# A change to a kernel

A Trainium2 kernel in raw Bass for eight cores. Each change is traced through the code before it is run; then its result is given, and at the end why.

## The inputs

From the reference program:

~~~python
kernel_name = 'mk_seq_postln_d2_jaxref_r8_812db2'
~~~

The reference program's inputs, by name, type and shape, before any split over the cores:

~~~text
L0_attn_x: float32 [4, 512, 512]
L0_attn_wq: float32 [512, 4096]
L0_attn_wk: float32 [512, 1024]
L0_attn_wv: float32 [512, 1024]
L0_attn_wo: float32 [4096, 512]
L0_ffn_w12: float32 [1024, 512]
L0_ffn_b12: float32 [1024]
L0_ffn_w3: float32 [512, 512]
L0_ffn_b3: float32 [512]
L1_attn_w_attn: float32 [512, 1536]
L1_attn_b_attn: float32 [1536]
L1_attn_w_proj: float32 [512, 512]
L1_attn_b_proj: float32 [512]
L1_ffn_w12: float32 [1024, 512]
L1_ffn_b12: float32 [1024]
L1_ffn_w3: float32 [512, 512]
L1_ffn_b3: float32 [512]
~~~

## The kernel

This version passes the check below. Parts that the changes do not touch are left out, as marked.

~~~python
import numpy as np
import concourse.bass as bass
from concourse import mybir
from contextlib import ExitStack
P = 128
CORES = 8
BATCH, SEQ, HID = 4, 512, 512
SHARE = CORES // BATCH
TT = SEQ // P
HC = HID // P
GROUPS, QH, HD = 8, 4, 128
L0_SCALE = float(HD) ** -0.5
# ... lines 13 to 27 left out
for _g in range(2, GROUPS):
# ... lines 29 to 33 left out
SLOPES = ((2.0 ** (-2.0 ** (-(np.log2(H1) - 3)))) ** np.arange(1, H1 + 1, dtype=np.float32)).astype(np.float32)
# ... lines 35 to 37 left out
def build(nc, x, xT, weights, b12, b12_rows, battn, bias_rows, rope, mask0, rel, ident, headscale, out):
# ... lines 39 to 41 left out
    with ctx:
        def sb(name, shape, dt=f32):
            return ctx.enter_context(nc.sbuf_tensor(name, shape, dt))
        def sem(name):
            return ctx.enter_context(nc.semaphore(name))
# ... lines 47 to 60 left out
        work = sb("work", [P, 5, 512])
# ... lines 62 to 83 left out
        cos_t, sin_t = tables[:, 0:SEQ], tables[:, SEQ:2 * SEQ]
        mask_t = tables[:, 2 * SEQ:3 * SEQ].rearrange("p (a k) -> p a k", a=2)
        bv_row, q_raw = tables[:, 0:HID], tables[:, HID:HID + OWN]
        work_all = work[:, :, :].rearrange("p a k -> p (a k)")
# ... lines 88 to 99 left out
        bank = [ctx.enter_context(nc.psum_tensor(f"bank{i}", [P, 512], f32)) for i in range(8)]
        A, S, T, O = bank[0:2], bank[2:4], bank[4:6], bank[6:8]
        SC, PJ = bank[0:3], bank[3]
        s_ident = sem("identity_loaded")
        s_rope = sem("rotary_and_mask_loaded")
        s_const = sem("constants_loaded")
        s_rel = sem("distances_loaded")
        s_hb = sem("halved_bias_ready")
        s_x = sem("x_loaded")
        s_xraw = [sem(f"x_transposed_loaded{c}") for c in range(HC)]
        s_x0_h = sem("x_transposed_high_done")
        s_x0 = sem("x_transposed_ready")
        s_stage = [sem(f"stage_full{i}") for i in range(2)]
        s_high = sem("weights_high_done")
        s_high0 = sem("first_weights_high_done")
        s_split = [sem(f"weights_split{i}") for i in range(2)]
        s_bias = sem("bias_row_loaded")
        s_bv = sem("value_bias_row_loaded")
        s_biased = sem("residual_biased")
        s_store = sem("out_stored")
        s_ln = sem("layernorm_done")
        s_tr = sem("xT_bank_full")
# ... lines 122 to 136 stand in the diff
        s_q = sem("q_ready")
        s_vT = sem("vT_copied")
        s_v_h = sem("v_high_done")
        s_v = sem("v_ready")
        s_masked = sem("scores_masked")
        s_exp = sem("exp_done")
        s_recip = sem("reciprocals_ready")
        s_p = sem("probs_ready")
        s_pT_h = sem("pT_high_done")
        s_pT = sem("pT_ready")
        s_aT_h = sem("aT_high_done")
        s_aT = sem("aT_ready")
        s_wo_last = sem("last_out_bank_full")
        s_whole = sem("last_out_added")
        s_up = sem("ffn_up_bank_full")
        s_tanh = sem("ffn_tanh_done")
        s_g = sem("gated_done")
        s_g_h = sem("gated_high_done")
        s_gT = sem("gated_ready")
        s_down = sem("ffn_down_bank_full")
        s_added = sem("ffn_down_added")
# ... lines 158 to 194 left out
        LAST = GROUPS - 1
# ... lines 196 to 205 left out
        def after(eng, s, count):
            if count > 0:
                eng.wait_ge(s, count)
# ... lines 209 to 240 left out
        def _(sp):
            def load_half(name, i):
                m = LOAD_NO[name]
                cols = LOADS[m][2] // 2
                after(sp, s_split[i], m)
# ... lines 246 to 249 left out
            def load_bias(k, used):
                after(sp, s_biased, used)
                sp.dma_start(bias_t[:, :], bias_rows[k]).then_inc(s_bias, 16)
            def stack(c):
                def move(dst, src, r):
                    for i, part in enumerate(src):
                        to, rows = slice(PR * i, PR * (i + 1)), slice(PR * r, PR * (r + 1))
                        sp.dma_start(word(dst[to, r]), word(part[rows, :, :])).then_inc(s1_stack[c % 2][r], 16)
                k_h1, k_l1 = k1[c % 2]
                sp.wait_ge(s1_k, c + 1)
                after(sp, s1_s, CU * (c - 1))
                keys = k_stack[c % 2].rearrange("p r (a k) -> p r a k", a=2)
                ahead = 1 if c < 2 else PAIRS
                for r in range(ahead):
                    move(keys, (k_h1, k_l1, k_h1), r)
                sp.wait_ge(s1_q, 2 * c + 2)
                for r in range(PAIRS):
                    move(q_stack[c % 2], (q1_h, q1_h, q1_l), r)
                    if r + ahead < PAIRS:
                        move(keys, (k_h1, k_l1, k_h1), r + ahead)
# ... lines 270 to 278 left out
            for dst, src in ((cos_t, rope[0]), (sin_t, rope[1]), (mask_t, mask0)):
                sp.dma_start(dst, src).then_inc(s_rope, 16)
# ... lines 281 to 284 left out
            for dst, src in ((headscale_t[:, :, :], headscale), (battn_t[:, :], battn), (b12_t[:, :], b12)):
                sp.dma_start(dst, src).then_inc(s_const, 16)
# ... lines 287 to 290 left out
            sp.wait_ge(s_masked, 16 * GROUPS)
# ... lines 292 to 295 left out
            stack(0)
            load("proj1")
            load_bias(2, 6)
            stack(1)
            load("up1b")
            stack(2)
            load("down1")
            stack(3)
# ... lines 304 to 310 left out
        def _(pool):
            def split(name):
                m = LOAD_NO[name]
                for i in range(2):
                    key, part, src = split_parts(name, i)
                    pool.wait_ge(s_stage[i], 16 * m + 16)
                    pool.sem_inc(s_seen["pool"], 1)
                    nc.gpsimd.tensor_copy(w_h[key][:, part], src).then_inc(s_high, 1)
                    pool.wait_ge(s_high, 2 * (m - EARLY) + i + 1)
                    nc.gpsimd.tensor_tensor(w_l[key][:, part], src, word(w_h[key][:, part]), ALU.subtract) \
                        .then_inc(s_split[i], 1)
            def add_bias(k, transposed, tiles):
                pool.wait_ge(s_bias, 16 * k + 16)
                pool.wait_ge(s_tr, transposed)
                for t in tiles:
                    nc.gpsimd.tensor_tensor(xn[:, t, :], xn[:, t, :], bias_t[:, :], ALU.add).then_inc(s_biased, 1)
            def add_own_bias(i):
# ... lines 328 to 330 left out
                nc.gpsimd.tensor_tensor(xn[:, t, :], xn[:, t, :], bias_t[:, :], ALU.add).then_inc(s_biased, 1)
            for name, _, _ in LOADS[EARLY:LOAD_NO["query1"]]:
                if name[0] in "kqo" and name[-1] in "234567" and len(name) <= 3:
                    g = int(name[-1]) - 2
                    if name[0] == "k":
                        pool.wait_ge(s_a[0], 3 * g + 2)
                    elif name[0] == "q":
                        pool.wait_ge(s_a[1], 3 * g + 3)
                    else:
                        pool.wait_ge(s_o[1], 4 * g + 4)
                elif name in ("up0a", "up0b"):
                    pool.wait_ge(s_a[1], 3 * (LAST - (name == "up0a")) + 3)
                elif name == "down0":
                    pool.wait_ge(s_o[1], 4 * (LAST - 1) + 4)
                elif name == "key1":
                    pool.wait_ge(s_a[0], 3 * LAST + 2)
# ... lines 347 to 364 left out
            for i, t in enumerate(OWN_TILES):
                pool.wait_ge(s2_tr, 2 * i + 2)
                nc.gpsimd.tensor_tensor(xn[:, t, :], xn[:, t, :], bias_t[:, :], ALU.add).then_inc(s_biased, 1)
        def three(out_ap, ah, al, bh, bl, first=True, last=True, skip=False):
            nc.tensor.matmul(out_ap, ah, bh, start=first, stop=False, skip_group_check=skip)
            nc.tensor.matmul(out_ap, ah, bl, start=False, stop=False, skip_group_check=skip)
            return nc.tensor.matmul(out_ap, al, bh, start=False, stop=last, skip_group_check=skip)
        def project(out_ap, name, width, col, moving, each=None, chunks=range(HC)):
            key, off = slot_of(name)
            for c in chunks:
                if each:
                    each(c)
                a = off + c * width + col
                last = three(out_ap, w_h[key][:, a:a + P], w_l[key][:, a:a + P],
                             moving(xT_h, c), moving(xT_l, c), c == 0, c == HC - 1)
            return last
        def all_tokens(part, c):
            return part[:, c, :]
        def own_tokens(part, c):
            return part[:, c, :].rearrange("p (y a s) -> p y a s", y=2, a=4)[:, :, 0:4:3, :]
        def down(out_ap, name, lo, chunks=range(4)):
            key, _ = slot_of(name)
            for c in chunks:
                last = three(out_ap, aT_h[:, c, lo:lo + P], aT_l[:, c, lo:lo + P],
                             w_h[key][:, c * 512:(c + 1) * 512], w_l[key][:, c * 512:(c + 1) * 512],
                             c == 0, c == 3)
            return last
# ... lines 392 to 397 stand in the diff
            def weights_ready(name):
                for i in range(2):
                    pe.wait_ge(s_split[i], LOAD_NO[name] + 1)
            def transpose_x(ev):
                ln, tiles, _ = TRANSPOSES[ev]
                after(pe, s_xT, 2 * ev)
                for i, t in enumerate(tiles):
                    pe.wait_ge(s_ln, LN_DONE[ln] + i + 1)
                    for c in range(HC):
                        at = (c % 2) * 256 + i * P
                        last = nc.tensor.transpose(T[c // 2][:, at:at + P], xn[:, t, c * P:(c + 1) * P], ident_t[:, :])
                        if i == 1 and c % 2:
                            last.then_inc(s_tr, 1)
            def xT_chunk(ev):
                def each(c):
                    if c % 2 == 0:
                        pe.wait_ge(s_xT, 2 * ev + c // 2 + 1)
                return each
            def project_early(out_ap, name, width, moving, ev):
                w, _ = slot_of(name)
                for c in range(HC):
                    if c % 2 == 0:
                        pe.wait_ge(s_tr_h, 2 * ev + c // 2 + 1)
                    a = slice(c * width, c * width + P)
                    nc.tensor.matmul(out_ap, w_h[w][:, a], moving(xT_h, c), start=c == 0, stop=False)
                    nc.tensor.matmul(out_ap, w_l[w][:, a], moving(xT_h, c), start=False, stop=False)
                for c in range(HC):
                    xT_chunk(ev)(c)
                    nc.tensor.matmul(out_ap, w_h[w][:, c * width:c * width + P], moving(xT_l, c), start=False,
                                     stop=c == HC - 1)
            def l0_step(n):
                front, back = n < GROUPS, n > 0
                n1, p, pb = n - 1, n % 2, (n - 1) % 2
                def x_chunk(c):
                    pe.wait_ge(s_x0, c + 1)
                    pe.wait_ge(s_split[c // 2], 1)
                def q_chunk(c):
                    pe.wait_ge(s_split[c // 2], 2)
# ... lines 436 to 452 stand in the diff
                    pe.wait_ge(s_q, 4 * n + h + 1)
                    if h == 0:
                        pe.wait_ge(s_k, n + 1)
                    for i in range(TT):
                        if i % 2 == 0:
                            after(pe, s_s_free[i // 2], 4 * n + h)
                        lo = P if i == 0 else 0
                        k0 = (i - 1) * P + lo
                        last = three(S[i // 2][:, (i % 2) * 256 + lo:(i % 2) * 256 + 256],
                                     q_h[:, h % 2, i * P:(i + 1) * P], q_l[:, h % 2, i * P:(i + 1) * P],
                                     k_h[:, p, k0:(i + 1) * P], k_l[:, p, k0:(i + 1) * P])
                        if i % 2 == 1:
                            last.then_inc(s_s[i // 2], 1)
                def transposes(n, h):
                    if n == 0 and h == 0:
                        pe.wait_ge(s_ident, 16)
                    pe.wait_ge(s_p, 4 * n + h + 1)
                    for b in range(2):
                        after(pe, s_t_free[b], (5 * n + h + (h > 0)) if b == 0 else (4 * n + h))
                        for k, (i, j) in enumerate(T_BLOCKS[b]):
# ... lines 473 to 476 left out
                def v_transposes():
                    pe.wait_ge(s_vT, n + 1)
                    after(pe, s_t_free[0], 5 * n + 1)
                    for t in range(TT):
                        last = nc.tensor.transpose(T[0][:, t * P:(t + 1) * P], work[:, 4, t * P:(t + 1) * P],
                                                   ident_t[:, :])
                    last.then_inc(s_t[0], 1)
                def pv(n, h):
# ... lines 485 to 488 left out
                    after(pe, s_o_free[b], 4 * n + h // 2)
# ... lines 490 to 493 left out
                                     pT_h[:, h % 2, seg], pT_l[:, h % 2, seg], j == 0, j == 3, skip=True)
                    last.then_inc(s_o[b], 1)
                def wo_tile(t):
                    b = t % 2
                    if t == 0:
                        weights_ready(f"o{n1}")
                        pe.wait_ge(s_aT, 4 * n1 + 3)
                    after(pe, s_o_free[b], 4 * n1 + 2 + t // 2)
                    if t == 0:
                        down(O[b][:, :], f"o{n1}", 0, range(3))
                        pe.wait_ge(s_aT, 4 * n1 + 4)
                        down(O[b][:, :], f"o{n1}", 0, (3,)).then_inc(s_o[b], 1)
                    else:
                        down(O[b][:, :], f"o{n1}", t * P).then_inc(s_o[b], 1)
                def wo_last(t, chunks):
                    for c in chunks:
                        if t == 0:
                            pe.wait_ge(s_aT, 4 * n1 + c + 1)
                        last = down(bank[t][:, :], f"o{n1}", t * P, (c,))
                    if chunks[-1] == HC - 1:
                        last.then_inc(s_wo_last, 1)
# ... lines 515 to 529 stand in the diff
                    q(n, 0)
                if back:
                    transposes(n1, 3)
                    if not front:
                        wo_chunk(0)
                    pv(n1, 2)
                if front and n != 1:
                    v(n)
                if front:
                    q(n, 1)
                if back:
                    if not front:
                        wo_chunk(1)
                    pv(n1, 3)
                if front:
                    scores(0)
                    q(n, 2)
                if back and not front:
                    wo_chunk(2)
                    wo_chunk(3)
                    for t in HALF_TILES[1]:
                        wo_last(t, range(QH))
                elif back:
                    wo_tile(0)
                if front:
                    scores(1)
                    if not back:
                        q(n, 3)
                    transposes(n, 0)
                    if not back:
                        k(1)
                if back and front:
                    wo_tile(1)
                if front:
                    if back:
                        q(n, 3)
                    v_transposes()
                    scores(2)
                    if not back:
                        q(1, 0)
                if back and front:
                    wo_tile(2)
                if front:
                    transposes(n, 1)
                if back and n < LAST:
                    wo_tile(3)
                if front:
# ... lines 577 to 579 left out
                if front:
                    pv(n, 0)
                    if not back:
                        v(1)
                    transposes(n, 2)
            def ffn_up(f, ms):
# ... lines 586 to 588 left out
                for m in ms:
# ... lines 590 to 592 left out
                    after(pe, s_g, 4 * (f - 1) + m + 1)
# ... lines 594 to 598 left out
            def ffn_down(f, chunks):
# ... lines 600 to 602 left out
                after(pe, s_added, f)
# ... lines 604 to 627 left out
            def l1_keys(c, chunks):
                if chunks[0] == 0:
                    pe.wait_ge(s1_qraw, c)
                    after(pe, s1_aT, c - 2)
# ... lines 632 to 645 left out
            def l1_scores(u):
# ... lines 647 to 652 left out
                after(pe, s1_masked, u - 2)
# ... lines 654 to 658 left out
            def l1_transposes(u):
                pe.wait_ge(s1_exp, u + 1)
                after(pe, s1_pT[u % 2], u // 2)
# ... lines 662 to 667 left out
            def l1_pv(u):
# ... lines 669 to 672 left out
                if g == 0 or u == group_end(g - 1):
                    after(pe, s1_nat, g - 1)
# ... lines 675 to 722 left out
            def own_up(i, half, parts=(0, 1)):
# ... lines 724 to 728 left out
                after(pe, s2_add, (half + 1) * i)
# ... lines 730 to 759 left out
            for n in range(GROUPS + 1):
# ... lines 761 to 814 left out
            own_up(0, 1, (1,))
            own_up(1, 0)
            own_gated_transposes(0, 0)
            own_gated_transposes(0, 1)
            own_up(1, 1)
            own_down(0, range(2))
            own_gated_transposes(1, 0)
            own_down(0, range(2, HC))
            own_gated_transposes(1, 1)
            own_down(1, range(HC))
        @block.scalar
        def _(act):
            def copy(dst, src):
                return nc.scalar.activation(dst, src, ACT.Copy)
            def transpose_x(ev):
                lo = TRANSPOSES[ev][2]
                for b in range(2):
                    act.wait_ge(s_tr, 2 * ev + b + 1)
                    copy(xT_h[:, 2 * b:2 * b + 2, lo:lo + 256], T[b][:, :].rearrange("p (c s) -> p c s", c=2)) \
                        .then_inc(s_tr_h, 1)
# ... lines 835 to 858 stand in the diff
                        act.wait_ge(s_masked, 16 * n + 4 * h + i + 1)
                        col = (h % 2) * 4 + i
                        nc.scalar.activation(probs[:, h % 2, i, lo:256], probs[:, h % 2, i, lo:256], ACT.Exp,
                                             bias=negmax[:, col:col + 1], scale=-1.0,
                                             accum_out=sums[:, col:col + 1]).then_inc(s_exp, 1)
                def scale_probs(h):
                    act.wait_ge(s_recip, 4 * n + h + 1)
                    c0 = (h % 2) * 4
                    for i in range(TT):
                        pr = probs[:, h % 2, i, P if i == 0 else 0:256]
                        last = nc.scalar.activation(pr, pr, ACT.Copy, scale=recips[:, c0 + i:c0 + i + 1])
                    last.then_inc(s_p, 1)
                def pT_high(n, h):
                    for b in range(2):
                        act.wait_ge(s_t[b], (5 * n + 1 + h + (h > 0)) if b == 0 else (4 * n + h + 1))
                        w = len(T_BLOCKS[b]) * P
                        copy(pT_h[:, h % 2, b * 512:b * 512 + w], T[b][:, 0:w]).then_inc(s_pT_h, 1)
                def v_high():
                    act.wait_ge(s_t[0], 5 * n + 2)
                    copy(v_hl[:, p, 0, :, :], T[0][:, :].rearrange("p (t d) -> p t d", d=P)).then_inc(s_v_h, 1)
                def aT_high(n, h):
# ... lines 880 to 892 stand in the diff
                if back:
# ... lines 894 to 923 stand in the diff
                act.wait_ge(s_up, 4 * f + m + 1)
                after(act, s_g, 4 * f + m - 1)
                nc.scalar.activation(work[:, m % 2, 0:256], bank[m][:, 0:256], ACT.Tanh, scale=0.5,
                                     bias=hb12_t[:, m:m + 1]).then_inc(s_tanh, 1)
            def gated_high(f, m):
                lo = FFNS[f][1]
                act.wait_ge(s_g, 4 * f + m + 1)
                copy(aT_h[:, m, lo:lo + 256], work[:, 2 + m % 2, 0:256]).then_inc(s_g_h, 1)
            def gather_own(i):
                act.wait_ge(s_tr, 2 * (2 + i) + 2)
                t = OWN_TILES[i]
                copy(xn[64:P, t, :], xn[64:P, t + 1, :]).then_inc(s1_own, 1)
            def l1_k_high(c):
                for r in range(PAIRS):
                    after(act, s1_stack[c % 2][r], 96 * (c // 2))
                act.wait_ge(s1_kproj, c + 1)
                nc.scalar.activation(k1[c % 2][0], K_BANK[c][:, :].rearrange("p (a k) -> p a k", a=2), ACT.Identity,
                                     bias=battn_t[:, CH + c:CH + c + 1]).then_inc(s1_kh, 1)
            def l1_q_raw(c):
                act.wait_ge(s1_qproj, c + 1)
                after(act, s1_q, 2 * c)
                nc.scalar.activation(q_raw, Q_BANK1[c][:, 0:OWN], ACT.Identity,
                                     bias=battn_t[:, c:c + 1]).then_inc(s1_qraw, 1)
            def l1_q_high(c):
                for r in range(PAIRS):
                    after(act, s1_stack[(c - 1) % 2][r], 96 * ((c + 1) // 2))
# ... lines 950 to 961 left out
            def l1_pT(u):
                act.wait_ge(s1_t, u + 1)
                after(act, s1_pv, u - 2)
                copy(pT1[:, u % 3, :], T[0][:, :]).then_inc(s1_pT[0], 1)
            def l1_aT_high(c):
                act.wait_ge(s1_natT, c + 1)
                copy(aT_h[:, c, 0:OWN], PJ[:, OWN:2 * OWN]).then_inc(s1_aT_h, 1)
            def l1_last_aT_high(i):
                act.wait_ge(s1_natT, CH + i)
                copy(aT_h[:, CH - 1, i * P:(i + 1) * P], LAST_OUT_BANK[i][:, 0:P]).then_inc(s1_aT_h, 1)
            def own_xT_high(i):
                for b in range(2):
                    act.wait_ge(s2_tr, 2 * i + b + 1)
                    copy(xT_h[:, 2 * b:2 * b + 2, i * P:(i + 1) * P],
# ... lines 976 to 980 left out
            def own_gated_high(i, half):
                act.wait_ge(s2_gtr, 2 * i + half + 1)
                copy(aT_h[:, 2 * half:2 * half + 2, i * P:(i + 1) * P],
                     GT_BANK[i][half][:, 0:256].rearrange("p (c s) -> p c s", c=2)).then_inc(s2_g_h, 1)
            def first_weights_high(name, i):
                key, part, src = split_parts(name, i)
                act.wait_ge(s_stage[i], 16 * LOAD_NO[name] + 16)
                copy(w_h[key][:, part], src).then_inc(s_high0, 1)
            def x_high(c):
                act.wait_ge(s_xraw[c], 16)
                copy(xT_h[:, c, :], x_raw[:, c, :]).then_inc(s_x0_h, 1)
# ... lines 992 to 997 left out
            for n in range(GROUPS + 1):
# ... lines 999 to 1047 left out
            own_gated_high(0, 1)
            own_tanh(1, 0)
            own_gated_high(1, 0)
            own_tanh(1, 1)
            own_gated_high(1, 1)
        @block.vector
        def _(dve):
            count = [0]
            def link(ins):
                count[0] += 1
                ins.then_inc(c_dve, 1)
                dve.wait_ge(c_dve, count[0])
            def low(dst, src, high):
                return nc.vector.tensor_tensor(dst, src, word(high), ALU.subtract)
            def transpose_x(ev):
                lo = TRANSPOSES[ev][2]
                for b in range(2):
                    dve.wait_ge(s_tr_h, 2 * ev + b + 1)
                    low(xT_l[:, 2 * b:2 * b + 2, lo:lo + 256], T[b][:, :].rearrange("p (c s) -> p c s", c=2),
                        xT_h[:, 2 * b:2 * b + 2, lo:lo + 256]).then_inc(s_xT, 1)
            def l0_step(n):
# ... lines 1069 to 1088 stand in the diff
                        q = (item - 1) % 2
                        low(q_l[:, q, :], rot, q_h[:, q, :]).then_inc(s_q, 1)
                def mask(h):
                    for i in range(TT):
                        lo = P if i == 0 else 0
                        col = (h % 2) * 4 + i
                        if i % 2 == 0:
                            dve.wait_ge(s_s[i // 2], 4 * n + h + 1)
                            dve.sem_inc(s_seen["dve"], 1)
                        nc.vector.tensor_tensor_reduce(
                            out=probs[:, h % 2, i, lo:256], in0=S[i // 2][:, (i % 2) * 256 + lo:(i % 2) * 256 + 256],
                            in1=mask_t[:, i % 2, lo:256], scale=-L0_SCALE, scalar=BIG, op0=ALU.add, op1=ALU.min,
                            accum_out=negmax[:, col:col + 1]).then_inc(s_masked, 1)
                        if i % 2 == 1:
                            dve.wait_ge(s_masked, 16 * n + 4 * h + i + 1)
                            dve.sem_inc(s_s_free[i // 2], 1)
                def invert_sums(h):
                    c0 = (h % 2) * 4
                    dve.wait_ge(s_exp, 16 * n + 4 * h + 4)
                    nc.vector.reciprocal(recips[:, c0:c0 + 4], sums[:, c0:c0 + 4]).then_inc(s_recip, 1)
                def pT_low(n, h):
# ... lines 1110 to 1115 left out
                    dve.sem_inc(s_pT, 1)
                def v_low():
                    dve.wait_ge(s_v_h, n + 1)
                    low(v_hl[:, p, 1, :, :], T[0][:, :].rearrange("p (t d) -> p t d", d=P),
                        v_hl[:, p, 0, :, :]).then_inc(s_v, 1)
                    dve.wait_ge(s_v, n + 1)
                    dve.sem_inc(s_t_free[0], 1)
                def aT_low(n, h):
                    dve.wait_ge(s_aT_h, 4 * n + h + 1)
                    low(aT_l[:, h, :], O[h % 2][:, :], aT_h[:, h, :]).then_inc(s_aT, 1)
                    dve.wait_ge(s_aT, 4 * n + h + 1)
                    dve.sem_inc(s_o_free[h % 2], 1)
                def accumulate(t):
                    if n1 == 0 and t == 0:
                        dve.wait_ge(s_x, 16)
                    if n1 == LAST:
                        dve.wait_ge(s_wo_last, t + 1)
                        nc.vector.tensor_tensor(xn[:, t, :], bank[t][:, :], xn[:, t, :], ALU.add).then_inc(s_whole, 1)
                        return
                    dve.wait_ge(s_o[t % 2], 4 * n1 + 3 + t // 2)
                    nc.vector.tensor_tensor(xn[:, t, :], O[t % 2][:, :], xn[:, t, :], ALU.add) \
# ... lines 1137 to 1145 stand in the diff
                    pT_low(n1, 3)
                if front:
                    rot_low(n, 1)
                if back:
# ... lines 1150 to 1160 stand in the diff
                    rot_low(n, 3)
                    pT_low(n, 0)
                if back:
                    accumulate(0)
                if front:
                    invert_sums(1)
                if back:
                    accumulate(1)
                if front:
                    rotate(n, 4)
                    v_low()
                    rot_low(n, 4)
                    mask(2)
                    invert_sums(2)
                else:
                    dve.wait_ge(s_whole, 2)
                    layernorm(0)
                if back:
                    accumulate(2)
                if front:
                    pT_low(n, 1)
                if back and n != LAST:
                    accumulate(3)
                if front:
                    mask(3)
# ... lines 1186 to 1189 left out
                if front:
                    invert_sums(3)
                    if n == 0:
                        rot_low(1, 0)
                    aT_low(n, 0)
                    pT_low(n, 2)
            def ln_tile_stats(k, t):
                link(nc.vector.bn_stats(stats[:, k, :], xn[:, t, :]))
                link(nc.vector.bn_aggr(meanvar[:, k, :], stats[:, k, :]))
# ... lines 1199 to 1203 left out
            def ln_rsqrt(ln, steps):
                cols = slice(ln_slot(ln, 0), ln_slot(ln, 0) + len(LN_TILES[ln]))
                var, y, z = (newton[:, k, cols] for k in range(3))
                for step in steps:
                    if step == 0:
                        link(nc.vector.tensor_scalar(var, meanvar[:, cols, 1], EPS, None, ALU.add))
                        link(nc.vector.tensor_scalar(y.bitcast(i32), var.bitcast(i32), 1, None, ALU.logical_shift_right))
                        link(nc.vector.tensor_scalar(y.bitcast(i32), y.bitcast(i32), -1.0, RSQRT_MAGIC, ALU.mult, ALU.add))
                    else:
                        link(nc.vector.tensor_tensor(z, y, y, ALU.mult))
                        link(nc.vector.scalar_tensor_tensor(z, z, -0.5, var, ALU.mult, ALU.mult))
                        link(nc.vector.scalar_tensor_tensor(y, z, 1.5, y, ALU.add, ALU.mult))
            def ln_apply(ln):
                for i, t in enumerate(LN_TILES[ln]):
                    k = ln_slot(ln, i)
                    nc.vector.tensor_scalar(xn[:, t, :], xn[:, t, :], meanvar[:, k, 0:1], newton[:, 1, k:k + 1],
                                            ALU.subtract, ALU.mult).then_inc(s_ln, 1)
# ... lines 1221 to 1224 left out
            def ffn_gate(f, m):
                e, g = work[:, m % 2, 0:256], work[:, 2 + m % 2, 0:256]
                dve.wait_ge(s_tanh, 4 * f + m + 1)
                link(nc.vector.tensor_scalar(e, e, 0.5, 0.5, ALU.mult, ALU.add))
                link(nc.vector.scalar_tensor_tensor(g, bank[m][:, 0:256], b12_t[:, m:m + 1], e, ALU.add, ALU.mult))
                nc.vector.scalar_tensor_tensor(g, bank[m][:, 256:512], b12_t[:, 4 + m:5 + m], g,
                                               ALU.add, ALU.mult).then_inc(s_g, 1)
            def gated_low(f, m):
                lo = FFNS[f][1]
                dve.wait_ge(s_g_h, 4 * f + m + 1)
                low(aT_l[:, m, lo:lo + 256], work[:, 2 + m % 2, 0:256], aT_h[:, m, lo:lo + 256]).then_inc(s_gT, 1)
            def ffn_residual(f):
                _, _, tiles = FFNS[f]
                dve.wait_ge(s_biased, 2 * f + 2)
                for i, t in enumerate(tiles):
                    dve.wait_ge(s_down, 2 * f + i + 1)
                    last = nc.vector.tensor_tensor(xn[:, t, :], O[i][:, :], xn[:, t, :], ALU.add)
                last.then_inc(s_added, 1)
                dve.wait_ge(s_added, f + 1)
            def l1_values(t):
# ... lines 1245 to 1247 left out
                nc.vector.tensor_tensor(v1[:, t, 0:HID], bank[V_BANK[t]][:, :], bv_row, ALU.add).then_inc(s1_v, 1)
            def l1_k_low(c):
                dve.wait_ge(s1_kh, c + 1)
                nc.vector.scalar_tensor_tensor(k1[c % 2][1], K_BANK[c][:, :].rearrange("p (a k) -> p a k", a=2),
                                               battn_t[:, CH + c:CH + c + 1], word(k1[c % 2][0]),
                                               ALU.add, ALU.subtract).then_inc(s1_k, 1)
            def l1_q_low(c):
                for e in range(2):
                    dve.wait_ge(s1_qh, 2 * c + e + 1)
                    nc.vector.scalar_tensor_tensor(q1_l[:, e, :], q_raw, headscale_t[:, c, e:e + 1],
                                                   word(q1_h[:, e, :]), ALU.mult, ALU.subtract).then_inc(s1_q, 1)
            def l1_mask(u):
                after(dve, s1_t, u - RING + 1)
                dve.wait_ge(s1_s, u + 1)
                dve.sem_inc(s_seen["dve"], 1)
                for H, which, cols in heads_of(u):
                    nm = (u % RING) * 2 + H % 2
                    last = nc.vector.tensor_tensor_reduce(
                        out=probs1[:, u % RING, cols], in0=SC[u % 3][:, cols],
                        in1=rel_t[:, XK:ROW] if which else rel_t[:, 0:XK],
                        scale=-slope(H), scalar=BIG, op0=ALU.add, op1=ALU.min, accum_out=negmax[:, nm:nm + 1])
                last.then_inc(s1_masked, 1)
            def l1_pT(u):
                dve.wait_ge(s1_t, u + 1)
                after(dve, s1_pv, u - 2)
                nc.vector.tensor_copy(pT1[:, u % 3, :], T[1][:, :]).then_inc(s1_pT[1], 1)
            def l1_normalise(g):
# ... lines 1275 to 1281 left out
                link(nc.vector.reciprocal(recips1[:, which, heads], sums1[:, which, heads]))
                dve.wait_ge(s1_pv, group_end(g))
                nc.vector.tensor_tensor(
                    nat[:, which, heads.start * D1:heads.stop * D1].rearrange("p w (h d) -> p w h d", d=D1),
                    O[g % 2][:, :].rearrange("p (w h d) -> p w h d", w=w, h=per)[:, :, :, 0:D1],
                    recips1[:, which, heads].unsqueeze(3).to_broadcast([P, w, per, D1]), ALU.mult).then_inc(s1_nat, 1)
# ... lines 1288 to 1294 left out
            def l1_residual(i):
# ... lines 1296 to 1298 left out
                link(nc.vector.tensor_tensor(xn[:, t, :], PROJ_BANK[i][:, :], xn[:, t, :], ALU.add))
# ... lines 1300 to 1306 left out
            def own_add(i, half):
# ... lines 1308 to 1310 left out
                nc.vector.tensor_tensor(gates[:, i, half, :], UP_BANK[half][:, :], brows[:, half, :], ALU.add) \
                    .then_inc(s2_add, 1)
            def own_gate(i, half):
                th, x1, x2 = tanhs[:, i, half, :], gates[:, i, half, 0:256], gates[:, i, half, 256:512]
                dve.wait_ge(s2_tanh, 2 * i + half + 1)
                link(nc.vector.scalar_tensor_tensor(th, th, 1.0, x1, ALU.add, ALU.mult))
                nc.vector.scalar_tensor_tensor(x1, th, 0.5, x2, ALU.mult, ALU.mult).then_inc(s2_g, 1)
            def own_gated_low(i, half):
                dve.wait_ge(s2_g_h, 2 * i + half + 1)
                dst = (slice(None), slice(2 * half, 2 * half + 2), slice(i * P, (i + 1) * P))
                low(aT_l[dst], GT_BANK[i][half][:, 0:256].rearrange("p (c s) -> p c s", c=2), aT_h[dst]).then_inc(s2_gT, 1)
            def own_residual(i):
# ... lines 1323 to 1325 left out
                link(nc.vector.tensor_tensor(xn[:, t, :], DOWN_BANK[i][:, :], xn[:, t, :], ALU.add))
                ln_tile_stats(i, t)
            def first_weights_low(name, i):
                key, part, src = split_parts(name, i)
                dve.wait_ge(s_high0, 2 * LOAD_NO[name] + i + 1)
                low(w_l[key][:, part], src, w_h[key][:, part]).then_inc(s_split[i], 1)
# ... lines 1332 to 1342 left out
            for n in range(GROUPS + 1):
                l0_step(n)
                if n == 0:
                    dve.wait_ge(s_const, 16 * N_CONST)
                    nc.vector.tensor_scalar(hb12_t[:, :], b12_t[:, :], 0.5, None, ALU.mult).then_inc(s_hb, 1)
# ... lines 1348 to 1428 left out
            ln_apply(6)
def token_order(share):
    own, other = np.arange(64) + 64 * share, np.arange(64) + 64 * (1 - share)
    local = [np.concatenate([own, other]), np.concatenate([other, own])]
    return local, np.concatenate([t * P + local[t % 2] for t in range(TT)])
def own_positions(order):
    return [np.concatenate([order[t * P:t * P + 64], order[(t + 1) * P + 64:(t + 2) * P]]) for t in (0, 2)]
def position_tables(share):
    local, order = token_order(share)
    half = HD // 2
    inv = (np.float32(10000.0) ** (-np.arange(half, dtype=np.float32) / np.float32(half))).astype(np.float32)
    ang = (inv[:, None] * order.astype(np.float32)[None, :]).astype(np.float32)
    cos, sin = np.cos(ang).astype(np.float32), np.sin(ang).astype(np.float32)
    masks = []
    for parity in range(2):
        q = local[parity][:, None]
        before = np.where(local[1 - parity][None, :] > q, 0.0, -BIG)
        same = np.where(local[parity][None, :] <= q, 0.0, -BIG)
        masks.append(np.concatenate([before, same], 1))
    rel = []
# ... lines 1449 to 1455 stand in the diff
    from concourse.bass_utils import run_bass_kernel_spmd as run
    g = {k: np.asarray(v) for k, v in inputs.items()}
    def slab(w):
        return np.ascontiguousarray(w.reshape(4, P, -1).transpose(1, 0, 2).reshape(P, -1))
    def rows(b):
        return np.ascontiguousarray(np.broadcast_to(b, (P, HID)))
    weights = {}
    gq = QH * HD
    for k in range(GROUPS):
        weights[f"q{k}"] = slab(g["L0_attn_wq"][:, k * gq:(k + 1) * gq])
        weights[f"kv{k}"] = slab(np.concatenate([g[n][:, k * HD:(k + 1) * HD] for n in ("L0_attn_wk", "L0_attn_wv")], 1))
        weights[f"o{k}"] = slab(g["L0_attn_wo"][k * gq:(k + 1) * gq])
    for n in range(LAYERS):
        w12 = g[f"L{n}_ffn_w12"].T
        for s in range(2):
            weights[f"up{n}{'ab'[s]}"] = slab(np.concatenate([w12[:, s * 256:(s + 1) * 256],
                                                              w12[:, 512 + s * 256:768 + s * 256]], 1))
        weights[f"down{n}"] = slab(g[f"L{n}_ffn_w3"].T)
    for k, name in enumerate(("query1", "key1", "value1")):
        weights[name] = slab(g["L1_attn_w_attn"][:, k * HID:(k + 1) * HID])
# ... lines 1476 to 1478 left out
    shared["b12"] = np.ascontiguousarray(g["L0_ffn_b12"].reshape(8, P).T)
    shared["b12_rows"] = np.ascontiguousarray(np.broadcast_to(
        g["L1_ffn_b12"].reshape(2, 2, 256).transpose(1, 0, 2).reshape(2 * HID), (P, 2 * HID)))
    shared["battn"] = np.ascontiguousarray(battn[:2 * HID].reshape(8, P).T)
    shared["bias_rows"] = np.stack([rows(b) for b in (g["L0_ffn_b3"], g["L1_attn_b_proj"], g["L1_ffn_b3"],
                                                      battn[2 * HID:])])
    shared["ident"] = np.eye(P, dtype=np.float32)
    row_head = np.arange(P) // D1
    shared["headscale"] = np.stack([np.stack([np.where(row_head % 2 == e, 1.0 / (D1 * SLOPES[c * HPC + row_head]), 0.0)
                                              for e in range(2)], 1) for c in range(CH)], 1).astype(np.float32)
    maps = []
    for core in range(CORES):
# ... lines 1491 to 1493 left out
        maps.append({**shared, **position_tables(share),
                     "x": np.ascontiguousarray(xb.reshape(TT, P, HID).transpose(1, 0, 2)),
                     "xT": np.ascontiguousarray(xb.T.reshape(HC, P, SEQ).transpose(1, 0, 2))})
# ... lines 1497 to 1502 left out
    whole = np.empty((BATCH, SEQ, HID), np.float32)
    for core in range(CORES):
# ... lines 1505 to 1508 left out
~~~

## The check

Each version is built for the chip and then run in the instruction-level simulator with its race detector on. The run must end, and the outputs must be finite and agree with the reference within bounds. A version can fail by a data race, a semaphore race, a deadlock, NaN or inf, wrong values, a read of memory that it has not written, or a refusal by the build. The simulator fills memory that was never written with NaN and refuses most reads of bytes that still belong to an earlier tile.

## Change 1, to the kernel above

~~~diff
--- before.py
+++ after.py
@@ -122,15 +122,12 @@
         s_tr_h = sem("xT_high_done")
         s_xT = sem("xT_ready")
         s_a = [sem(f"proj_bank_full{i}") for i in range(2)]
-        s_a_free = [sem(f"proj_bank_free{i}") for i in range(2)]
         s_s = [sem(f"score_bank_full{i}") for i in range(2)]
         s_s_free = [sem(f"score_bank_free{i}") for i in range(2)]
         s_t = [sem(f"transpose_bank_full{i}") for i in range(2)]
         s_t_free = [sem(f"transpose_bank_free{i}") for i in range(2)]
         s_o = [sem(f"out_bank_full{i}") for i in range(2)]
         s_o_free = [sem(f"out_bank_free{i}") for i in range(2)]
-        s_swap = [sem(f"swapped{i}") for i in range(2)]
-        s_swap_free = [sem(f"swapped_free{i}") for i in range(2)]
         s_rot = sem("rotated")
         s_rot_h = sem("rotated_high_done")
         s_k = sem("k_ready")
@@ -392,6 +389,8 @@
         Q_BANK = ((1, 0), (1, 1), (0, 2), (1, 2))
         def k_bank(n):
             return O[1] if n == 1 else A[0]
+        def rope_bank(n, item):
+            return k_bank(n) if item == 0 else A[Q_BANK[item - 1][0]]
         T_BLOCKS = [[(0, 0), (1, 0), (1, 1), (2, 1)], [(2, 2), (3, 2), (3, 3)]]
         @block.tensor
         def _(pe):
@@ -436,17 +435,23 @@
                 def k(n):
                     if n > 0:
                         weights_ready(f"kv{n}")
-                    if n != 1:
-                        after(pe, s_a_free[0], 3 * n)
+                    if n > 1:
+                        pe.wait_ge(s_q, 4 * n - 2)
                     project(k_bank(n)[:, :], f"kv{n}", 256, 0, all_tokens, x_chunk if n == 0 else None).then_inc(s_a[0], 1)
                 def v(n):
-                    after(pe, s_a_free[0], 3 * n + (n != 1))
+                    if n == 1:
+                        pe.wait_ge(s_q, 2)
+                    else:
+                        pe.wait_ge(s_k, n + 1)
                     project(A[0][:, :], f"kv{n}", 256, P, all_tokens).then_inc(s_a[0], 1)
                 def q(n, h):
                     if h == 0 and n > 0:
                         weights_ready(f"q{n}")
                     b, use = Q_BANK[h]
-                    after(pe, s_a_free[b], 3 * n + use)
+                    if h == 1:
+                        pe.wait_ge(s_vT, n + 1)
+                    else:
+                        after(pe, s_q, 4 * n + (0, 0, 1, 3)[h])
                     project(A[b][:, :], f"q{n}", 512, h * P, all_tokens, q_chunk if n == h == 0 else None) \
                         .then_inc(s_a[b], 1)
                 def scores(h):
@@ -515,15 +520,15 @@
                 def wo_chunk(c):
                     if c == 0:
                         weights_ready(f"o{n1}")
+                        pe.wait_ge(s_q, 4 * GROUPS)
                         for b in range(2):
-                            pe.wait_ge(s_a_free[b], 3 * GROUPS)
                             pe.wait_ge(s_s_free[b], 4 * GROUPS)
                     for t in HALF_TILES[0]:
                         wo_last(t, (c,))
                 if front and n != 1:
                     k(n)
                 if n == 1:
-                    pe.wait_ge(s_a_free[0], 3 + 1)
+                    pe.wait_ge(s_k, 2)
                 if back:
                     pv(n1, 1)
                 if front and n != 1:
@@ -835,24 +840,13 @@
             def l0_step(n):
                 front, back = n < GROUPS, n > 0
                 n1, p = n - 1, n % 2
-                def swap(n, item):
-                    b, use = (0, 0) if item == 0 else Q_BANK[item - 1]
-                    sbuf = item % 2
-                    sidx = (3 * n + item // 2) if sbuf == 0 else (2 * n + item // 2)
-                    src = k_bank(n) if item == 0 else A[b]
-                    act.wait_ge(s_a[b], 3 * n + use + 1)
-                    after(act, s_swap_free[sbuf], sidx)
-                    copy(work[0:64, sbuf, :], src[64:128, :])
-                    copy(work[64:128, sbuf, :], src[0:64, :]).then_inc(s_swap[sbuf], 1)
                 def high(n, item):
                     dst = k_h[:, n % 2, :] if item == 0 else q_h[:, (item - 1) % 2, :]
                     act.wait_ge(s_rot, 5 * n + item + 1)
-                    copy(dst, work[:, 2 + item % 2, :]).then_inc(s_rot_h, 1)
+                    copy(dst, rope_bank(n, item)[:, :]).then_inc(s_rot_h, 1)
                 def v_copy():
                     act.wait_ge(s_a[0], 3 * n + 2)
                     copy(work[:, 4, :], A[0][:, :]).then_inc(s_vT, 1)
-                    act.wait_ge(s_vT, n + 1)
-                    act.sem_inc(s_a_free[0], 1)
                 def exps(h):
                     for i in range(TT):
                         lo = P if i == 0 else 0
@@ -880,13 +874,9 @@
                     act.wait_ge(s_o[h % 2], 4 * n + h // 2 + 1)
                     copy(aT_h[:, h, :], O[h % 2][:, :]).then_inc(s_aT_h, 1)
                 if front and n != 1:
-                    swap(n, 0)
                     high(n, 0)
                 if back:
                     aT_high(n1, 1)
-                if front:
-                    swap(n, 1)
-                if back:
                     pT_high(n1, 3)
                 if front:
                     high(n, 1)
@@ -894,30 +884,25 @@
                     aT_high(n1, 2)
                 if front:
                     v_copy()
-                    swap(n, 2)
+                    high(n, 2)
                 if back:
                     aT_high(n1, 3)
                 if front:
-                    high(n, 2)
                     exps(0)
-                    swap(n, 3)
                     scale_probs(0)
                     high(n, 3)
                     pT_high(n, 0)
                     exps(1)
                     scale_probs(1)
-                    swap(n, 4)
                     v_high()
                     high(n, 4)
                     exps(2)
-                    if n == 0:
-                        swap(1, 0)
                     scale_probs(2)
                     pT_high(n, 1)
                     exps(3)
-                    scale_probs(3)
                     if n == 0:
                         high(1, 0)
+                    scale_probs(3)
                     aT_high(n, 0)
                     pT_high(n, 2)
             def ffn_tanh(f, m):
@@ -1069,20 +1054,16 @@
                 front, back = n < GROUPS, n > 0
                 n1, p = n - 1, n % 2
                 def rotate(n, item):
-                    b = 0 if item == 0 else Q_BANK[item - 1][0]
-                    sbuf = item % 2
-                    sidx = (3 * n + item // 2) if sbuf == 0 else (2 * n + item // 2)
-                    rot = work[:, 2 + item % 2, :]
-                    dve.wait_ge(s_swap[sbuf], sidx + 1)
-                    src = k_bank(n) if item == 0 else A[b]
-                    nc.vector.tensor_tensor(rot, src[:, :], cos_t, ALU.mult).then_inc(s_a_free[b], 1)
-                    link(nc.vector.tensor_tensor(work[:, sbuf, :], work[:, sbuf, :], sin_t, ALU.mult))
-                    nc.vector.tensor_tensor(rot, rot, work[:, sbuf, :], ALU.add).then_inc(s_rot, 1)
-                    dve.wait_ge(s_rot, 5 * n + item + 1)
-                    dve.sem_inc(s_swap_free[sbuf], 1)
+                    b, use = (0, 0) if item == 0 else Q_BANK[item - 1]
+                    src, cross = rope_bank(n, item), work[:, 0, :]
+                    dve.wait_ge(s_a[b], 3 * n + use + 1)
+                    nc.vector.tensor_tensor(cross[0:64, :], src[64:128, :], sin_t[64:128, :], ALU.mult)
+                    link(nc.vector.tensor_tensor(cross[64:128, :], src[0:64, :], sin_t[0:64, :], ALU.mult))
+                    link(nc.vector.tensor_tensor(src[:, :], src[:, :], cos_t, ALU.mult))
+                    nc.vector.tensor_tensor(src[:, :], src[:, :], cross, ALU.add).then_inc(s_rot, 1)
                 def rot_low(n, item):
                     dve.wait_ge(s_rot_h, 5 * n + item + 1)
-                    rot = work[:, 2 + item % 2, :]
+                    rot = rope_bank(n, item)[:, :]
                     if item == 0:
                         low(k_l[:, n % 2, :], rot, k_h[:, n % 2, :]).then_inc(s_k, 1)
                     else:
@@ -1137,9 +1118,10 @@
                         .then_inc(s_o_free[t % 2], 1)
                 if front and n != 1:
                     rotate(n, 0)
-                    rot_low(n, 0)
                 if back:
                     aT_low(n1, 1)
+                if front and n != 1:
+                    rot_low(n, 0)
                 if front:
                     rotate(n, 1)
                 if back:
@@ -1150,11 +1132,11 @@
                     aT_low(n1, 2)
                 if front:
                     rotate(n, 2)
+                    mask(0)
                 if back:
                     aT_low(n1, 3)
                 if front:
                     rot_low(n, 2)
-                    mask(0)
                     invert_sums(0)
                     rotate(n, 3)
                     mask(1)
@@ -1449,7 +1431,7 @@
     for q, keys in zip(own_positions(order), (XK, YK)):
         r = order[None, :keys] - q[:, None]
         rel.append(np.where(r <= 0, r, -BIG))
-    return {"rope": np.stack([np.concatenate([cos, cos]), np.concatenate([-sin, sin])]),
+    return {"rope": np.stack([np.concatenate([cos, cos]), np.concatenate([sin, -sin])]),
             "mask0": np.stack(masks, 1).astype(np.float32), "rel": np.concatenate(rel, 1).astype(np.float32)}
 def kernel(**inputs):
     import concourse.bacc as bacc
~~~

### Trace

1. The hunks, in order.
- Semaphores: `s_a_free`, `s_swap` and `s_swap_free` are removed.
- `rope_bank(n, item)` is added: O[1] or A[0] for keys, `A[Q_BANK[item-1][0]]` for queries.
- PE `k`, `v`, `q`: the waits on `s_a_free` become waits on `s_q`, `s_k` and `s_vT`.
- PE `wo_chunk` and n == 1: `s_q >= 32` and `s_k >= 2`.
- ACT: `swap` is gone, `high` reads the projection bank, and `v_copy` no longer frees a bank. `high(n, 2)` now comes before `aT_high(n1, 3)`, and `high(1, 0)` before `scale_probs(3)`.
- DVE `rotate`: works in place in PSUM, with `cross = work[:, 0, :]` as scratch. `rot_low` reads the PSUM bank.
- DVE order: `rot_low(n, 0)` comes after `aT_low(n1, 1)`, and `mask(0)` comes before `aT_low(n1, 3)`.
- Host: the sine table's halves change sign.

2. Is the arithmetic of `rotate` kept? Before, `work[0:64]` held src[64:128] and was multiplied by the first half, -sin. Now `cross[0:64]` is src[64:128] times `sin_t[64:128]`, which is -sin in the new table. The other half is src[0:64] times +sin. The values match.

3. Are the operands legal? Each product takes one PSUM input and one SBUF input, both starting at partition 64 or both at 0. Outputs are fp32. The Trainium skill's PSUM page allows VectorE one PSUM tensor input and 4-byte writes to PSUM. The last add has src in PSUM and cross in SBUF. Legal.

4. Is there a hazard inside DVE? The second product is linked, and VectorE is strict FIFO, so both products are finished before `src *= cos`. That is linked too, ahead of the add. `cross` is reused by the next `rotate`, but each `rotate` is preceded by the `rot_low` of the item before it. That `rot_low` waits on `s_rot_h`, which ACT raises only after `s_rot`. Order shown: rotate 0, low 0, rotate 1, low 1, rotate 2, low 2, rotate 3, low 3, rotate 4, low 4. The reuse is closed.

5. Who reads each bank last now? `Q_BANK = ((1, 0), (1, 1), (0, 2), (1, 2))` is an unchanged context line. So A[1] holds q0, then q1, then q3, and A[0] holds k, v, then q2. The final reader of a query bank is now `low(q_l..., rot, q_h...)` on DVE, which raises `s_q`: to 4n+1 for q0, 4n+2 for q1, 4n+3 for q2 and 4n+4 for q3.

6. `k(n)` for n > 1 waits `s_q >= 4n - 2`. At n = 2 that is 6, while q2 of group 1 in A[0] finishes at 7. Can k(2) overwrite it? PE issued q(1, 3) earlier, and that waited for `4*1 + 3 = 7`. At n = 7, k needs 27 and q(6, 3) waited for 27. The short count is covered by an earlier wait.

7. `v(1)` waits `s_q >= 2`, while q2 of group 0 needs 3. PE passed q(0, 3), which waits for 3, before v(1) in step 0. Covered. For other n, `v(n)` waits `s_k >= n+1`, which is the last read of k in A[0]. k(1) is in O[1], and pv(0, 1) is preceded by `s_k >= 2`. Closed.

8. `q(n, 0)` writes A[1] after `s_q >= 4n`, the last read of q3 in the previous group. Closed.

9. `q(n, 1)` takes the branch `if h == 1: pe.wait_ge(s_vT, n + 1)`. It writes A[1], where q0 still lies. Does `s_vT` cover all readers of q0?
- ACT order is `high(n, 1)`, perhaps `aT_high(n1, 2)`, then `v_copy()`. ACT's own read of A[1] is covered by its FIFO, and DVE's `rotate(n, 1)` by the `s_rot >= 5n+2` wait inside `high`.
- DVE's `rot_low(n, 1)` waits `s_rot_h >= 5n+2`, then reads A[1] and raises `s_q` to 4n+1. Nothing in `v_copy` waits for this. It waits only `s_a[0] >= 3n+2`, a PE increment.
- `s_vT` therefore reaches n+1 independently of the DVE read.

10. Does another earlier PE wait close it? At n = 0 PE runs k(0), q(0, 0), v(0) (after `s_k >= 1`), then q(0, 1) after `s_vT >= 1`. `s_k` comes from `rot_low(0, 0)`, before `rotate(0, 1)`, so it does not cover `rot_low(0, 1)`. The wait `s_q >= 1` in `scores(0)` follows q(0, 1). For n = 3, transposes(2, 3) and pv(2, 2) wait on group 2 results. On DVE, `aT_low(n1, 2)` stands after `rot_low(n, 1)`, but it needs pv(n1, 2), and q(n, 1) does not wait for it. At n = 7 the waits are the same. No edge is found.

11. Is the overlap real? At n = 0, `high(0, 1)` releases `rot_low(0, 1)` on DVE and lets ACT go straight to `v_copy`. If v(0) is already full, the two reads run side by side, and the PE start of q(0, 1) depends only on the ACT one. PE writing the bank while DVE reads it is the collision the Trainium skill's PSUM page describes. With a slower v the read may finish first, but no semaphore requires it.

12. The other q waits: `q(n, 2)` writes A[0] after v. PE has already passed `s_vT >= n+1` in q(n, 1), so it is safe, and its `s_q >= 4n+1` protects nothing on A[0]. `q(n, 3)` waits for 4n+3, beyond q1's 4n+2. The q1 and q2 waits would fit if q1 were in A[0] and q2 in A[1], which the printed `Q_BANK` does not say.

13. Deadlock? q(n, 3) needs `rot_low(n, 3)`, which follows `mask(1)` on DVE. PE issues scores(1) before q(n, 3), and scores(1) needs only `s_q >= 4n+2`. ACT's `high(n, 3)` follows `scale_probs(0)`, fed by `invert_sums(0)`, which precedes `rotate(n, 3)`. `mask(0)` ahead of `aT_low(n1, 3)` needs scores(0), which PE issues after pv(n1, 3) without waiting on that low. In step 0, `high(1, 0)` needs a rotate that lies in the lines left out. No cycle shows.

14. The arithmetic, operands, scratch reuse and other bank handovers hold. The unordered pair is PE's q(n, 1) write to A[1] against DVE's `rot_low(n, 1)` read of it. It exists from group 0 on, and a race detector should report it before any wrong value is compared. The forecast is a data race on a PSUM bank.

Verdict before the run: it fails with a data race (chance of passing: 5 in 100).

### Result

The version failed with a data race.

~~~text
PsumBankConflict: PSUM bank conflict (core 0): PE WRITE(bank1) and the earlier DVE READ(bank1) both use PSUM bank 1, partitions 0-31, and nothing orders them: the earlier instruction is DVE instruction #19 and engine PE is only synchronized with DVE instructions through #18.
Prior Instruction I-5555 : DVE TensorTensor wait:S[rotated_high_done]>=2 out=[dt.float32r@q_hl_set+1024:[[2048, 128], [1, 512]]] in=[dt.float32@bank1_set:[[512, 128], [1, 512]], dt.float32@q_hl_set:[[2048, 128], [1, 512]]] op=AluOpType.subtract  update:S[q_ready]++1
Current Instruction I-740 :  PE Matmult wait:S[vT_copied]>=1 out=[dt.float32@bank1_set:[[512, 128], [1, 512]]] in=[dt.float32r@xT_h_set:[[2048, 128], [1, 512]], dt.float32r@wq0_h_set+128:[[2048, 128], [1, 128]]] start_tensor_calc=True stop_tensor_calc=False tile_size=(128, 128) tile_position=(0, 0) 
~~~

## Trying a fix

Step 9 found it: bank1 is A[1], the PE Matmult behind `vT_copied`>=1 is q(0, 1), and the DVE subtract behind `rotated_high_done`>=2 is rot_low(0, 1). The new waits assume q1 in A[0] and q2 in A[1]; `Q_BANK` was left behind, so it must follow.

~~~diff
--- before.py
+++ after.py
@@ -387,5 +387,5 @@
                              c == 0, c == 3)
             return last
-        Q_BANK = ((1, 0), (1, 1), (0, 2), (1, 2))
+        Q_BANK = ((1, 0), (0, 2), (1, 1), (1, 2))
         def k_bank(n):
             return O[1] if n == 1 else A[0]
~~~

A[0] then holds k, v, q1 and A[1] holds q0, q2, q3. The waits 4n - 2, `s_vT`, 4n+1 and 4n+3 each name the previous tenant's last read. Each `s_a` still counts three per group, and q3 stays last for the weight waits on the Pool. The risk is a second fault in the reordered ACT and DVE steps or in left-out lines; the traced orders show no cycle. Chance of passing: 86 in 100.

The patched version passed the check.

The patched version passed, so new bank assignment and new waits agree under the detector; it was not run on a chip. The patch cures the fault and adds no wait, and the in-place rotation stays whole. One wording needs its exception: "A[0] then holds k, v, q1" fails at n = 1, since `k_bank(1)` is O[1], although k(1) still counts on `s_a[0]`. The printed hunks show no other place to mend.

## Why change 1 failed

The deciding rule is in the message and on the Trainium skill's PSUM page: accesses by two engines to one bank and quadrant need ordering. Before the change, `rot` lay in `work`, and `s_a_free[1] >= 3n + 1`, raised by the last DVE product reading the bank, protected q0. On a chip an overlap raises a collision and corrupts reads, so harm is possible there (not run).

The trace in hindsight. Steps 9 and 10 decided it, and the run reported that pair at group 0. Step 12 foresaw the bank assignment that the patched version uses.

Step 13 is false in "scores(1) needs only `s_q >= 4n+2`": `scores` also waits on `s_s_free[i // 2]`, for 4n+1. `mask(0)` supplies both counts earlier on DVE, so its conclusion stands.

Steps 6 and 7 recount correctly: 6 against 7, 26 against 27, and 2 against 3, each covered by an earlier `q(n, 3)`. Step 13 left `rotate(1, 0)` to lines left out. The stop at the conflict does not settle its deadlock finding for the failing version. The patched version, with other banks for q1 and q2 but the same order on every engine, ran to the end.

To carry over. When a kernel makes an intermediate stay in its PSUM bank, find the bank's new last reader on every engine and check that each next writer is ordered after those reads, by its own wait, by an earlier wait on its engine or through other engines, under the bank assignment actually in force.
